# A change to a kernel

A Trainium2 kernel in raw Bass. Each change is traced through the code before it is run; then its result is given, and at the end why.

## The inputs

The reference program's inputs, by name, type and shape:

~~~text
L0_attn_x: float32 [8, 512, 128]
L0_attn_Wq: float32 [128, 128]
L0_attn_bq: float32 [128]
L0_attn_Wk: float32 [128, 128]
L0_attn_bk: float32 [128]
L0_attn_Wv: float32 [128, 128]
L0_attn_bv: float32 [128]
L0_attn_gamma: float32 [128]
L0_attn_beta: float32 [128]
L0_ffn_ln_scale: float32 [128]
L0_ffn_ln_bias: float32 [128]
L0_ffn_attn_w: float32 [128, 128]
L0_ffn_attn_b: float32 [128]
L0_ffn_gate_w: float32 [8, 128]
L0_ffn_w1: float32 [8, 128, 512]
L0_ffn_b1: float32 [8, 512]
L0_ffn_w2: float32 [8, 512, 128]
L0_ffn_b2: float32 [8, 128]
L0_ffn_next_w: float32 [128, 128]
L0_ffn_next_b: float32 [128]
~~~

## The kernel

This version passes the check below. Parts that the changes do not touch are left out, as marked.

~~~python
from contextlib import ExitStack
import concourse.bass as bass
from concourse import mybir
F32 = mybir.dt.float32
BF16 = mybir.dt.bfloat16
I32 = mybir.dt.int32
ALU = mybir.AluOpType
ACT = mybir.ActivationFunctionType
AX = mybir.AxisListType
P = 128
B, T, C = 8, 512, 128
HEADS, DH = 16, 8
E, HID = 8, 512
MB = 2
NT = B * T // P
TB = T // P
STEPS = B // MB
MT = NT // MB
GROUPS = ((0, 2 * TB), (2 * TB, NT - 2 * TB))
EC = T // 2
HC = HID // P
G = 4
NG = HEADS // G
PARTS = 3
# ... lines 25 to 27 left out
COPIES = (PARTS, 2 * PARTS - 1)
# ... lines 29 to 32 left out
class Tokens:
    def __init__(self, eng):
        self.eng, self.counts = eng, {}
    def next(self, sem, n=1):
        key = id(sem)
        count = self.counts.get(key, (sem, 0))[1] + n
        self.counts[key] = (sem, count)
        return count
    def settle(self):
        for sem, count in self.counts.values():
            self.eng.sem_inc(sem, -count)
        self.counts = {}
def rsqrt_newton(link, dve, y, t, a, steps):
    link(dve.tensor_scalar(t.bitcast(I32), a.bitcast(I32), 1, None, ALU.logical_shift_right))
    link(dve.tensor_scalar(y.bitcast(I32), t.bitcast(I32), -1, RSQRT_SEED, ALU.mult, ALU.add))
    for _ in range(steps):
        link(dve.tensor_tensor(t, y, y, ALU.mult))
        link(dve.tensor_tensor(t, t, a, ALU.mult))
        link(dve.tensor_scalar(t, t, -0.5, 1.5, ALU.mult, ALU.add))
        link(dve.tensor_tensor(y, y, t, ALU.mult))
def row_sum(link, dve, total, s16, s8, s4, s2, src):
    add = dve.tensor_tensor
    link(dve.tensor_reduce(s16, src.rearrange("p n (k l) -> p n l k", l=16), AX.X, ALU.add))
    v = s16.rearrange("p n (a b l) -> p n a b l", a=2, b=2)
    link(add(s8, v[:, :, :, 0, :], v[:, :, :, 1, :], ALU.add))
    link(add(s4, s8[:, :, 0, :], s8[:, :, 1, :], ALU.add))
    v = s4.rearrange("p n (a b) -> p n a b", b=2)
    link(add(s2, v[:, :, :, 0], v[:, :, :, 1], ALU.add))
    link(add(total, s2[:, :, 0], s2[:, :, 1], ALU.add))
# ... lines 62 to 64 left out
def build_program(nc, ctx, x, wq, wk, wv, wattn, wnext, w1, w2, cols, rows, out):
    def sb(name, shape, dt=F32, where=ctx):
        return where.enter_context(nc.sbuf_tensor(name, shape, dt))
    def sem(name):
        return ctx.enter_context(nc.semaphore(name))
    x_tiles = x.rearrange("b (n p) c -> p (b n) c", p=P)
    out_tiles = out.rearrange("b (n p) c -> p (b n) c", p=P)
    q_dram = nc.dram_tensor("q_scratch", (B, PARTS, DH, HEADS, T), BF16, kind="Internal").ap()
    k_dram = nc.dram_tensor("k_scratch", (B, 2 * PARTS - 1, DH, HEADS, T), BF16, kind="Internal").ap()
    mask_dram = nc.dram_tensor("mask_scratch", (NT, P), BF16, kind="Internal").ap()
    x_all = sb("x_all", [P, NT, C])
    xn_all = sb("xn_all", [P, NT, C])
    gate_all = sb("gate_all", [P, NT, C])
    v_all = sb("v_all", [P, NT, HEADS * VW])
    zero_all = sb("zero_all", [P, NT])
    live_all = sb("live_all", [P, NT])
    ones_b = sb("ones_b", [PARTS, T], BF16)
    ident = sb("ident", [P, P])
    ident_b = sb("ident_b", [P, P], BF16)
# ... lines 84 to 89 stand in the diff
    assert NG * G * T == 2 * E * HID == 2 * E * HC * C
    w1_sb = w1_room[:, :].rearrange("p (e h) -> p e h", e=E)
    w2_sb = w2_room[:, :].rearrange("p (e j d) -> p e j d", e=E, j=HC)
    def stack_of(room):
        return room[:, :].bitcast(BF16).rearrange("p (g h t) -> p g h t", g=NG, h=G)
# ... lines 95 to 100 stand in the diff
        src = q_dram[bass.ds(b, 1), :, :, G * g:G * g + G, :].rearrange("b p d h t -> (b p d) (h t)")
        for r in range(PARTS):
            sp.dma_start(qx[par][PARTS * DH * r:PARTS * DH * (r + 1), g].rearrange("p h t -> p (h t)"),
                         src).then_inc(stack_in[par][g], 16)
    def load_keys(sp, b, par, g):
        for r in range(PARTS):
# ... lines 107 to 121 stand in the diff
        wq_sb, wk_sb, wv_sb = s1("wq_sb", [P, C]), s1("wk_sb", [P, C]), s1("wv_sb", [P, C])
        wattn_sb, wnext_sb = s1("wattn_sb", [P, C]), s1("wnext_sb", [P, C])
        cols_sb = s1("cols_sb", [P, cols.shape[1]])
# ... lines 125 to 127 left out
        ones_p = s1("ones_p", [P, P], BF16)
        bias_rest = s1("bias_rest", [P, 2, C])
        bias_part = s1("bias_part", [P, PARTS, 2, C], BF16)
        bias_rows = s1("bias_rows", [P, 2, C], BF16)
        s16, s8, s4 = s1("s16", [P, NT, 16]), s1("s8", [P, NT, 2, 4]), s1("s4", [P, NT, 4])
        s2 = s1("s2", [P, NT, 2])
        win = s1("win", [P, NT, 4])
        small = s1("small", [P, 16, NT])
        cen, work = xn_all, gate_all
        quo = s1("quo", [P, TB, C])
        qhi = s1("qhi", [P, TB, C])
        qlo = s1("qlo", [P, TB, C])
        xl_st = s1("xl_st", [P, 2, TB, C])
        shift = s1("shift", [P, NT])
        xnT = s1("xnT", [P, 2, T])
        xlT = s1("xlT", [P, T])
        xaT = s1("xaT", [P, T])
        hid = s1("hid", [P, 2, HC, EC])
# ... lines 146 to 154 stand in the diff
        x_in = [sem(f"x_in{k}") for k in range(len(GROUPS))]
        rows_in, bias_ready = sem("rows_in"), sem("bias_ready")
        pool_self = sem("pool_self")
        w_in, w_ffn_in = sem("w_in"), sem("w_ffn_in")
        blank, consts = sem("blank"), sem("consts")
        dve_self, act_self = sem("dve_self"), sem("act_self")
        xn_ready, sums_ready = sem("xn_ready"), sem("sums_ready")
        lanes_ready, seeds_ready = sem("lanes_ready"), sem("seeds_ready")
        xl_ready = sem("xl_ready")
        trx_done, trl_done = sem("trx_done"), sem("trl_done")
        q_done, k_done, v_done = sem("q_done"), sem("k_done"), sem("v_done")
        xa_done, h_done, eo_done, next_done = sem("xa_done"), sem("h_done"), sem("eo_done"), sem("next_done")
        w2_done = sem("w2_done")
# ... lines 168 to 177 stand in the diff
        with nc.Block() as block:
            @block.sync
            def _(sp):
                for k, (t0, n) in enumerate(GROUPS):
                    sp.dma_start(x_all[:, t0:t0 + n, :], x_tiles[:, t0:t0 + n, :]).then_inc(x_in[k], 16)
                    if k == 0:
                        sp.dma_start(rows_sb[:, :, :],
                                     rows.unsqueeze(0).broadcast_to([P, 4, C])).then_inc(rows_in, 16)
                    if k == 1:
                        for dst, src in ((wq_sb, wq), (wk_sb, wk), (wattn_sb, wattn), (wv_sb, wv), (wnext_sb, wnext)):
                            sp.dma_start(dst[:, :], src).then_inc(w_in, 16)
# ... lines 189 to 192 left out
                tok = Tokens(sp)
                for i in range(B):
                    for o in range(2):
# ... lines 196 to 216 stand in the diff
                pool.memset(ident_b[:, :], 0.0).then_inc(blank, 1)
                pool.memset(causal[:, :], 0.0).then_inc(blank, 1)
                pool.memset(causalT[:, :], 0.0).then_inc(blank, 1)
# ... lines 220 to 223 left out
                for t in (ident, ident_b):
# ... lines 225 to 227 left out
                                   pattern=[[-1, P]], channel_multiplier=1).then_inc(blank, 1)
                pool.affine_select(out=causalT[:, :], in_=causalT[:, :], compare_op=ALU.is_ge, fill=-BIG, base=0,
                                   pattern=[[1, P]], channel_multiplier=-1).then_inc(blank, 1)
# ... lines 231 to 237 stand in the diff
                    ins.then_inc(pool_self, 1)
                    pool.wait_ge(pool_self, chain[0])
                pool.wait_ge(rows_in, 16)
                both = rows_sb[:, 0:2, :]
                link(pool.tensor_copy(bias_part[:, 0], both))
                link(pool.tensor_tensor(bias_rest[:, :, :], both, bias_part[:, 0], ALU.subtract))
                link(pool.tensor_copy(bias_part[:, 1], bias_rest[:, :, :]))
                link(pool.tensor_tensor(bias_part[:, 2], bias_rest[:, :, :], bias_part[:, 1], ALU.subtract))
                for p in range(PARTS):
                    on_p = slice(32 * p, 32 * p + 1)
                    link(pool.tensor_copy(bias_rows[on_p, :, :], bias_part[on_p, p]))
                pool.sem_inc(bias_ready, 1)
                tt = pool.tensor_tensor
                def second_roots(tok, group):
                    at = slice(group[0], group[0] + group[1])
                    pool.wait_ge(seeds_ready, tok.next(seeds_ready))
                    for _ in range(3):
                        link(tt(t2[:, at], y2[:, at], y2[:, at], ALU.mult))
                        link(tt(t2[:, at], t2[:, at], v2[:, at], ALU.mult))
                        link(pool.tensor_scalar(t2[:, at], t2[:, at], -0.5, 1.5, ALU.mult, ALU.add))
                        link(tt(y2[:, at], y2[:, at], t2[:, at], ALU.mult))
                def totals(tok, i):
                    at = slice(TB * i, TB * i + TB)
                    pool.wait_ge(lanes_ready, tok.next(lanes_ready))
                    v = s16[:, at, :].rearrange("p n (a b l) -> p n a b l", a=2, b=2)
                    link(tt(s8[:, at, :, :], v[:, :, :, 0, :], v[:, :, :, 1, :], ALU.add))
                    link(tt(s4[:, at, :], s8[:, at, 0, :], s8[:, at, 1, :], ALU.add))
                    v = s4[:, at, :].rearrange("p n (a b) -> p n a b", b=2)
                    link(tt(s2[:, at, :], v[:, :, :, 0], v[:, :, :, 1], ALU.add))
                    link(tt(rem[:, at], s2[:, at, 0], s2[:, at, 1], ALU.add))
                    link(pool.tensor_scalar(shift[:, at], rem[:, at], -1.0 / C, None, ALU.mult))
                    link(tt(shift[:, at], shift[:, at], y2[:, at], ALU.mult))
                    pool.sem_inc(sums_ready, 1)
                tok = Tokens(pool)
                for i in range(B):
                    if i == 0:
                        second_roots(tok, GROUPS[0])
# ... lines 275 to 280 stand in the diff
                chain = [0]
                def link(ins):
                    chain[0] += 1
# ... lines 284 to 295 stand in the diff
                                           AX.X, ALU.add))
                    link(tt(var[:, at], win[:, at, 0], win[:, at, 1], ALU.add))
                    link(tt(var[:, at], var[:, at], win[:, at, 2], ALU.add))
                    link(tt(var[:, at], var[:, at], win[:, at, 3], ALU.add))
                    link(dve.tensor_scalar(a[:, at], var[:, at], 1.0 / C, 1e-5, ALU.mult, ALU.add))
                def roots(group):
                    at = slice(group[0], group[0] + group[1])
# ... lines 303 to 306 left out
                    link(tt(sl_, s_, sh_, ALU.subtract))
                    link(tt(t_, sh_, sh_, ALU.mult))
                    link(tt(rem_, a_, t_, ALU.subtract))
                    link(tt(t_, sh_, sl_, ALU.mult))
                    link(dve.scalar_tensor_tensor(out=rem_, in0=t_, scalar=-2.0, in1=rem_, op0=ALU.mult, op1=ALU.add))
                    link(tt(t_, sl_, sl_, ALU.mult))
                    link(tt(rem_, rem_, t_, ALU.subtract))
                    link(tt(t_, rem_, y_, ALU.mult))
                    link(dve.scalar_tensor_tensor(out=s_, in0=t_, scalar=0.5, in1=s_, op0=ALU.mult, op1=ALU.add))
                    link(dve.tensor_scalar(sh_.bitcast(I32), s_.bitcast(I32), TOP12, None, ALU.bitwise_and))
                    link(tt(sl_, s_, sh_, ALU.subtract))
                    link(dve.reciprocal(r_, s_))
                    link(dve.tensor_scalar(nr_, r_, -1.0, None, ALU.mult))
                def quotients(i):
                    tiles = slice(TB * i, TB * i + TB)
                    cu, wu = cen[:, tiles, :], work[:, tiles, :]
                    link(tt(quo[:, :, :], cu, r[:, tiles].unsqueeze(2).broadcast_to([P, TB, C]), ALU.mult))
                    link(dve.tensor_scalar(qhi[:, :, :].bitcast(I32), quo[:, :, :].bitcast(I32), TOP12, None, ALU.bitwise_and))
                    link(tt(qlo[:, :, :], quo[:, :, :], qhi[:, :, :], ALU.subtract))
                    for in0, by, in1, op, dst in (
                            (qhi, sh, cu, ALU.subtract, wu), (qlo, sh, wu, ALU.add, wu),
                            (qhi, sl, wu, ALU.add, wu), (qlo, sl, wu, ALU.add, wu),
                            (wu, nr, quo, ALU.add, xn_all[:, tiles, :])):
                        for k in range(TB):
                            at = TB * i + k
                            ins = dve.scalar_tensor_tensor(out=dst[:, k, :], in0=in0[:, k, :], scalar=by[:, at:at + 1],
                                                           in1=in1[:, k, :], op0=ALU.mult, op1=op)
                        link(ins)
                    dve.sem_inc(xn_ready, 1)
                def second_seeds(group):
                    at = slice(group[0], group[0] + group[1])
                    link(dve.tensor_scalar(v2[:, at], var[:, at], 1.0 / C, None, ALU.mult))
                    link(tt(v2[:, at], v2[:, at], r[:, at], ALU.mult))
                    link(tt(v2[:, at], v2[:, at], r[:, at], ALU.mult))
                    link(dve.tensor_scalar(v2[:, at], v2[:, at], 1e-5, None, ALU.add))
                    rsqrt_newton(link, dve, y2[:, at], t2[:, at], v2[:, at], 0)
                    dve.sem_inc(seeds_ready, 1)
                def sums(i):
                    tiles = slice(TB * i, TB * i + TB)
                    dve.tensor_reduce(s16[:, tiles, :], xn_all[:, tiles, :].rearrange("p n (k l) -> p n l k", l=16),
                                      AX.X, ALU.add).then_inc(lanes_ready, 1)
                def masks():
                    dve.wait_ge(sums_ready, B)
# ... lines 350 to 373 stand in the diff
                second_seeds(GROUPS[0])
                sums(0)
# ... lines 376 to 405 stand in the diff
                        ins = act.activation(xl_st[:, i % 2, k, :], xn_all[:, TB * i + k, :], ACT.Identity,
                                             bias=shift[:, TB * i + k:TB * i + k + 1],
                                             scale=y2[:, TB * i + k:TB * i + k + 1])
                    ins.then_inc(xl_ready, 1)
                def norm_out(tok, n):
                    act.wait_ge(trx_done, tok.next(trx_done))
                    act.activation(xnT[:, n % 2, :], banks[:, TRX, :], ACT.Copy).then_inc(xnT_ready, 1)
                def second_out(tok):
                    act.wait_ge(trl_done, tok.next(trl_done))
                    act.activation(xlT[:, :], banks[:, TRL, :], ACT.Identity, bias=ln_bias,
                                   scale=ln_scale).then_inc(xlT_ready, 1)
# ... lines 417 to 431 stand in the diff
                second_out(tok)
                product_out(tok)
                for i in range(B):
# ... lines 435 to 449 stand in the diff
                            if j % 2 == 0:
                                act.wait_ge(h_done, tok.next(h_done))
                            ins = act.activation(hid[:, h, j, :],
                                                 banks[:, bank + j // 2, EC * (j % 2):EC * (j % 2) + EC],
# ... lines 454 to 465 stand in the diff
                        ins = act.activation(eoT[:, EC * h:EC * h + EC], banks[:, XB, EC * h:EC * h + EC],
                                             ACT.Identity, bias=b2[2 * n + h])
                    ins.then_inc(eoT_ready, 1)
# ... lines 469 to 475 stand in the diff
                pe.wait_ge(w_in, 16 * 6)
                pe.wait_ge(consts, 2)
                def normed(tok, i):
                    pe.wait_ge(xn_ready, tok.next(xn_ready))
                    for k in range(TB):
                        ins = pe.transpose(banks[:, TRX, P * k:P * k + P], xn_all[:, TB * i + k, :], ident[:, :])
                    ins.then_inc(trx_done, 1)
                def second_normed(tok, i):
                    pe.wait_ge(xl_ready, tok.next(xl_ready))
                    for k in range(TB):
                        ins = pe.transpose(banks[:, TRL, P * k:P * k + P], xl_st[:, i % 2, k, :], ident[:, :])
                    ins.then_inc(trl_done, 1)
                def attn_product(tok, n):
                    pe.wait_ge(xlT_ready, tok.next(xlT_ready))
                    mm(banks[:, XB, :], wattn_sb[:, :], xlT[:, :], start=True, stop=False)
                    pe.wait_ge(xnT_ready, tok.next(xnT_ready))
                    mm(banks[:, XB, :], ident[:, :], xnT[:, n % 2, :], start=False, stop=True).then_inc(xa_done, 1)
# ... lines 493 to 496 left out
                def bias_first(row):
                    return mm(banks[:, VB, :], ones_p[:, :],
                              bias_rows[:, row:row + 1, :].broadcast_to([P, TB, C]), start=True, stop=False)
                def next_product():
                    pe.wait_ge(eoT_ready, tok.next(eoT_ready))
                    bias_first(1).then_inc(w2_done, 1)
                    for k in range(TB):
                        ins = mm(banks[:, VB, P * k:P * k + P], eoT[:, P * k:P * k + P], wnext_sb[:, :],
                                 start=False, stop=(k == TB - 1))
                    ins.then_inc(next_done, 1)
                for i in range(B):
                    n = i % STEPS
                    xT = xnT[:, n % 2, :]
                    mm(banks[:, QB, :], wq_sb[:, :], xT, start=True, stop=True).then_inc(q_done, 1)
                    mm(banks[:, KB, :], wk_sb[:, :], xT, start=True, stop=True).then_inc(k_done, 1)
                    pe.wait_ge(vb_free, tok.next(vb_free))
                    if i == 0:
                        pe.wait_ge(bias_ready, 1)
                    bias_first(0)
                    for k in range(TB):
# ... lines 517 to 522 stand in the diff
                    for h in range(2):
                        bank = H0B if h == 0 else QB
                        if h == 1:
                            pe.wait_ge(vb_free, tok.next(vb_free))
                        for j in range(HC):
                            ins = mm(banks[:, bank + j // 2, EC * (j % 2):EC * (j % 2) + EC],
                                     w1_sb[:, 2 * n + h, P * j:P * j + P], xaT[:, EC * h:EC * h + EC],
# ... lines 530 to 539 stand in the diff
                            ins = mm(banks[:, XB, EC * h:EC * h + EC], w2_sb[:, 2 * n + h, j, :],
                                     hid[:, h, j, :], start=(j == 0), stop=(j == HC - 1))
                    ins.then_inc(eo_done, 1)
                    if i < B - 1:
# ... lines 544 to 546 left out
                    if i < B - 1:
                        attn_product(tok, i + 1)
    with ExitStack() as two:
        def s2b(name, shape, dt=F32):
            return sb(name, shape, dt, two)
# ... lines 552 to 558 stand in the diff
        vg = s2b("vg", [P, NG, TB, G, VP])
        pt = s2b("pt", [P, PT0[TB]])
        mx = s2b("mx", [P, 2, G, TB])
        mneg = s2b("mneg", [P, 2, G * TB])
        mparts = s2b("mparts", [P, 2, P], BF16)
        mT = s2b("mT", [PARTS * G * TB, 2, P], BF16)
        ots = s2b("ots", [P, T])
        rec = s2b("rec", [P, TB, G, 2])
        att = s2b("att", [P, TB, C])
        res = s2b("res", [P, TB, C])
        seed = s2b("seed", [P, 2, TB])
# ... lines 570 to 580 stand in the diff
            "mparts_ready", "mt_done", "mT_ready", "misc_free"))
        st_done, exp_done, p_free = sem("st_done"), sem("exp_done"), sem("p_free")
        ot_done, ots_ready, otr_done = sem("ot_done"), sem("ots_ready"), sem("otr_done")
# ... lines 584 to 589 stand in the diff
            def _(sp):
                def maxima(tok, par, g):
                    sp.wait_ge(mT_ready, tok.next(mT_ready))
                    sp.dma_start(qx[par][MROW + 1:STACK, g].rearrange("p h (n t) -> p (h n) t", t=P),
                                 mT[:, g % 2, :]).then_inc(mrow_in[g % 2], 16)
# ... lines 595 to 601 stand in the diff
                        if g < NG - 1:
                            maxima(tok, par, g + 1)
                        elif not last:
                            maxima(tok, 1 - par, 0)
                        if not last:
                            load(b + 1, 1 - par, g)
                        if g == 3 and not first:
                            store(tok, b - 1)
                    if last:
# ... lines 611 to 615 left out
                def store(tok, b):
# ... lines 617 to 619 left out
                    sp.sem_inc(out_free, 1)
                tok = Tokens(sp)
                maxima(tok, 0, 0)
                for b in range(B):
                    batch(tok, b)
            @block.gpsimd
            def _(pool):
                pool.sem_inc(out_free, 1)
                tt = pool.tensor_tensor
                chain = [0]
                def link(ins):
                    chain[0] += 1
                    ins.then_inc(pool_self, 1)
                    pool.wait_ge(pool_self, chain[0])
                def maxima(tok, u):
                    pool.wait_ge(mx_ready, tok.next(mx_ready))
                    part = [mparts[:, u % 2, G * TB * p:G * TB * (p + 1)] for p in range(PARTS)]
                    link(pool.tensor_scalar(mneg[:, 0], mx[:, u % 2].rearrange("p h n -> p (h n)"), -1.0, None, ALU.mult))
                    link(pool.tensor_copy(part[0], mneg[:, 0]))
                    link(tt(mneg[:, 1], mneg[:, 0], part[0], ALU.subtract))
                    link(pool.tensor_copy(part[1], mneg[:, 1]))
                    tt(part[2], mneg[:, 1], part[1], ALU.subtract).then_inc(mparts_ready, 1)
                def values_in(b, g):
                    pool.tensor_copy(vg[:, g, :, :, VW * (g % 2):VW * (g % 2 + 1)],
                                     v_all[:, b * TB:b * TB + TB, G * VW * g:G * VW * (g + 1)].rearrange(
                                         "p n (h w) -> p n h w", w=VW))
                def normalise(tok):
                    var, y = seed[:, 0], seed[:, 1]
                    pool.wait_ge(stats_ready, tok.next(stats_ready))
                    for _ in range(3):
                        link(tt(newton[:, :], y, y, ALU.mult))
                        link(tt(newton[:, :], newton[:, :], var, ALU.mult))
                        link(pool.tensor_scalar(newton[:, :], newton[:, :], -0.5, 1.5, ALU.mult, ALU.add))
                        link(tt(y, y, newton[:, :], ALU.mult))
# ... lines 654 to 672 stand in the diff
                    for g in range(NG):
                        if not (last and g >= NG - 2):
                            maxima(tok, g + 2)
                        if g == 0 and not first:
                            values_in(b, NG - 1)
                        if g > 0 and not last:
                            values_in(b + 1, g - 1)
# ... lines 680 to 687 stand in the diff
                    values_in(0, g)
                link(pool.memset(mparts[:, :, :], 0.0))
                tok = Tokens(pool)
                for u in range(2):
                    maxima(tok, u)
                for b in range(B):
                    batch(tok, b)
            @block.vector
            def _(dve):
                chain = [0]
                def link(ins):
                    chain[0] += 1
                    ins.then_inc(dve_self, 1)
                    dve.wait_ge(dve_self, chain[0])
                tt = dve.tensor_tensor
                def chunk(tok, u, c):
                    q, heads = SCHUNKS[c]
                    w = P * (q + 1)
                    dve.wait_ge(s_done, tok.next(s_done))
                    ins = dve.tensor_reduce(mx[:, u % 2, heads[0]:heads[-1] + 1, q],
                                            banks[:, S0 + c % RING, 0:w * len(heads)].rearrange(
                                                "p (h k) -> p h k", k=w), AX.X, ALU.max)
                    if c + 1 < len(SCHUNKS):
                        ins.then_inc(s_free, 1)
                    else:
                        link(ins)
                        dve.sem_inc(s_free, 1)
                        dve.sem_inc(mx_ready, 1)
                def attended(tok, b, pair):
                    dve.wait_ge(otr_done, tok.next(otr_done))
                    v = banks[:, MISC, :].rearrange("p (n j w) -> p n j w", n=TB, j=G)[:, :, :, 0:VP].rearrange(
# ... lines 719 to 728 left out
                    dve.sem_inc(misc_free, 1)
                def last_rows():
# ... lines 731 to 733 left out
                    for k in range(0, TB, 2):
# ... lines 735 to 739 left out
                        link(tt(res[:, two, :], res[:, two, :], mix[:, 0, two, :], ALU.mult))
                        tt(mixed[:, two, :], res[:, two, :], mix[:, 1, two, :], ALU.add).then_inc(half_out, 1)
                def batch_stats(tok, b, piece):
                    if piece == 0:
                        dve.wait_ge(res_free, tok.next(res_free))
                        link(tt(res[:, :, :], att[:, :, :], xn_all[:, bass.ds(b * TB, TB), :], ALU.add))
# ... lines 746 to 753 left out
                    if piece == 3:
                        link(dve.tensor_scalar(seed[:, 0], aggr[:, :, 1], 1e-8, None, ALU.add))
                        rsqrt_newton(link, dve, seed[:, 1], bits[:, :], seed[:, 0], 0)
                        dve.sem_inc(stats_ready, 1)
                def batch(tok, b):
                    first, last = b == 0, b == B - 1
                    for g in range(NG):
                        for c in range(NCH):
                            if not (last and g >= NG - 2):
# ... lines 763 to 765 left out
                            if not first:
# ... lines 767 to 770 left out
                                        batch_stats(tok, b - 1, piece)
                    if last:
                        attended(tok, b, 1)
# ... lines 774 to 781 stand in the diff
                tok = Tokens(dve)
                for u in range(2):
                    for c in range(NCH):
                        chunk(tok, u, c)
                for b in range(B):
                    batch(tok, b)
            @block.scalar
            def _(act):
                def maxima(tok, u):
                    act.wait_ge(mt_done, tok.next(mt_done))
                    act.activation(mT[:, u % 2, :], banks[:, MISC, :].bitcast(BF16)[0:PARTS * G * TB, 0:P],
                                   ACT.Copy).then_inc(act_self, 1)
# ... lines 794 to 799 stand in the diff
                def weights(k, h0, nh):
                    n = T - P * k
                    return pt[:, PT0[k] + h0 * n:PT0[k] + (h0 + nh) * n]
                def batch(tok, b):
                    first, last = b == 0, b == B - 1
                    for g in range(NG):
                        for j, (k, heads) in enumerate(KCHUNKS):
# ... lines 807 to 809 left out
                            act.activation(weights(k, heads[0], len(heads)),
                                           banks[:, ST0 + j % RING, 0:(T - P * k) * len(heads)],
                                           ACT.Exp, scale=SCALE).then_inc(exp_done, 1)
                            if j == 3 and g % 2 == 0 and not (first and g == 0):
# ... lines 814 to 822 stand in the diff
                for b in range(B):
                    batch(tok, b)
            @block.tensor
            def _(pe):
                mm = pe.matmul
                def chunk(tok, par, u, c):
                    q, heads = SCHUNKS[c]
                    g, w = u % NG, P * (q + 1)
                    by = par if u < NG else 1 - par
                    pe.wait_ge(s_free, tok.next(s_free))
                    for i, h in enumerate(heads):
                        o = banks[:, S0 + c % RING, w * i:w * i + w]
                        mm(o, qx[by][0:MROW + 1, g, h, P * q:P * q + P], kx[by][0:MROW + 1, g, h, 0:w],
                           start=True, stop=False)
                        ins = mm(o[:, w - P:w], ident_b[:, :], causal[:, :], start=False, stop=True)
                    ins.then_inc(s_done, 1)
                def maxima(tok, u):
                    pe.wait_ge(mparts_ready, tok.next(mparts_ready))
                    pe.wait_ge(misc_free, tok.next(misc_free))
                    pe.transpose(banks[:, MISC, :].bitcast(BF16)[:, 0:P], mparts[:, u % 2],
                                 ident_b[:, :]).then_inc(mt_done, 1)
                def keys(tok, par, g, j):
                    k, heads = KCHUNKS[j]
                    n = T - P * k
                    pe.wait_ge(exp_done, tok.next(exp_done))
                    for i, h in enumerate(heads):
                        o = banks[:, ST0 + j % RING, n * i:n * i + n]
                        mm(o, kx[par][0:STACK, g, h, P * k:P * k + P], qx[par][0:STACK, g, h, P * k:T],
                           start=True, stop=False)
                        ins = mm(o[:, 0:P], ident_b[:, :], causalT[:, :], start=False, stop=True)
                    ins.then_inc(st_done, 1)
                def values(g, k):
                    n = T - P * k
# ... lines 856 to 866 left out
                def batch(tok, b):
                    par, first, last = b % 2, b == 0, b == B - 1
# ... lines 869 to 894 left out
                    if last:
                        pe.wait_ge(exp_done, tok.next(exp_done, RING))
# ... lines 897 to 901 left out
                for u in range(2):
                    pe.wait_ge(stack_in[0][u], tok.next(stack_in[0][u], UNIT_DMAS))
# ... lines 904 to 935 left out
~~~

## The check

Each version is built for the chip and then run in the instruction-level simulator with its race detector on. The run must end, and the outputs must be finite and agree with the reference within bounds. A version can fail by a data race, a semaphore race, a deadlock, NaN or inf, wrong values, a read of memory that it has not written, or a refusal by the build. The simulator fills memory that was never written with NaN and refuses most reads of bytes that still belong to an earlier tile.

## Change 1, to the kernel above

~~~diff
--- before.py
+++ after.py
@@ -84,6 +84,7 @@
     causal = sb("causal", [P, P], BF16)
     causalT = sb("causalT", [P, P], BF16)
     rows_sb = sb("rows_sb", [P, 4, C])
+    half = sb("half", [P, 2, C])
     STACK = MROW + 1 + PARTS
     UNIT_DMAS = 16 * (2 * PARTS + 1)
     w1_room, w2_room = sb("w1_room", [P, E * HID]), sb("w2_room", [P, E * HC * C])
@@ -95,6 +96,7 @@
     q_own, k_own = sb("q_own", [P, E * HID]), sb("k_own", [P, E * HID])
     qx, kx = [stack_of(q_own), stack_of(w1_room)], [stack_of(k_own), stack_of(w2_room)]
     stack_in = [[sem(f"stack_in{par}_{g}") for g in range(NG)] for par in range(2)]
+    mask_in = sem("first_mask_in")
     ones_in = [sem("ones_in_even"), sem("ones_in_odd")]
     banks = ctx.enter_context(nc.psum_tensor("banks", [P, 8, 512], F32))
     def load_queries(sp, b, par, g):
@@ -107,15 +109,17 @@
             src = k_dram[bass.ds(b, 1), r:r + PARTS, :, G * g:G * g + G, :].rearrange("b p d h t -> (b p d) (h t)")
             sp.dma_start(kx[par][PARTS * DH * r:PARTS * DH * (r + 1), g].rearrange("p h t -> p (h t)"),
                          src).then_inc(stack_in[par][g], 16)
-    def load_mask(sp, b, par, g):
+    def load_mask(sp, b, par, g, done):
         src = mask_dram[bass.ds(b * TB, TB), :].rearrange("n t -> (n t)")
         sp.dma_start(kx[par][MROW:MROW + 1, g],
-                     src.unsqueeze(0).unsqueeze(0).broadcast_to([1, G, T])).then_inc(stack_in[par][g], 16)
+                     src.unsqueeze(0).unsqueeze(0).broadcast_to([1, G, T])).then_inc(done, 16)
     def load_ones(sp, par):
         sp.dma_start(qx[par][MROW:MROW + 1].rearrange("p g h t -> p (g h) t"),
                      ones_b[0:1, :].unsqueeze(1).broadcast_to([1, HEADS, T])).then_inc(ones_in[par], 16)
         sp.dma_start(kx[par][MROW + 1:STACK].rearrange("p g h t -> p (g h) t"),
                      ones_b[:, :].unsqueeze(1).broadcast_to([PARTS, HEADS, T])).then_inc(ones_in[par], 16)
+    RING = 3
+    S0, ST0, OT, MISC = 0, RING, 2 * RING, 2 * RING + 1
     with ExitStack() as one:
         def s1(name, shape, dt=F32):
             return sb(name, shape, dt, one)
@@ -146,9 +150,7 @@
         eoT = s1("eoT", [P, T])
         full = s1("full", [P, 2, T])
         rest = s1("rest", [P, 2, T])
-        parts = s1("parts", [P, 2, PARTS, T], BF16)
-        gel = s1("gel", [P, T])
-        tah = s1("tah", [P, T])
+        parts = s1("parts", [P, 2, 2, PARTS, T], BF16)
         mask_b = s1("mask_b", [P, NT], BF16)
         maskT = s1("maskT", [NT, P], BF16)
         TRX, TRL, QB, KB, VB, XB, H0B = range(7)
@@ -168,10 +170,10 @@
         xnT_ready, xlT_ready = sem("xnT_ready"), sem("xlT_ready")
         split_ready, mid_ready = sem("split_ready"), sem("mid_ready")
         hid_ready, eoT_ready = sem("hid_ready"), sem("eoT_ready")
-        tah_ready, vb_free = sem("tah_ready"), sem("vb_free")
+        vb_free = sem("vb_free")
         rest_ready, low_ready = sem("rest_ready"), sem("low_ready")
-        xaT_ready, gate_done = sem("xaT_ready"), sem("gate_done")
-        parts_out = [sem("q_parts_out"), sem("k_parts_out")]
+        xaT_ready = sem("xaT_ready")
+        parts_out = [[sem(f"q_parts_out{s}"), sem(f"k_parts_out{s}")] for s in range(2)]
         mask_ready, maskT_done, maskT_ready, mask_out = (sem(n) for n in (
             "mask_ready", "maskT_done", "maskT_ready", "mask_out"))
         mean, var, a, y, t, s, sh, sl, r, nr, rem, v2, y2, t2 = (small[:, k, :] for k in range(14))
@@ -196,21 +198,17 @@
                         sp.wait_ge(low_ready, tok.next(low_ready))
                         for k in range(COPIES[o]):
                             dst = (q_dram, k_dram)[o][i:i + 1, k].rearrange("b d h t -> (b h) d t")
-                            sp.dma_start(dst, parts[:, o, k % PARTS, :]).then_inc(parts_out[o], 16)
+                            sp.dma_start(dst, parts[:, i % 2, o, k % PARTS, :]).then_inc(parts_out[i % 2][o], 16)
                     if i == 1:
                         load_ones(sp, 0)
                     if 2 <= i < 2 + NG:
                         load_queries(sp, 0, 0, i - 2)
                         load_keys(sp, 0, 0, i - 2)
-                sp.wait_ge(maskT_ready, 1)
-                sp.dma_start(mask_dram, maskT[:, :]).then_inc(mask_out, 16)
-                sp.wait_ge(mask_out, 16)
-                for g in range(NG):
-                    load_mask(sp, 0, 0, g)
                 sp.wait_ge(w2_done, B)
                 load_ones(sp, 1)
                 for o in range(2):
-                    sp.wait_ge(parts_out[o], 16 * COPIES[o] * (B + 1))
+                    for s in range(2):
+                        sp.wait_ge(parts_out[s][o], 16 * COPIES[o] * (B // 2 + 1))
             @block.gpsimd
             def _(pool):
                 pool.memset(ident[:, :], 0.0).then_inc(blank, 1)
@@ -231,7 +229,6 @@
                 pool.memset(v_all[:, :, :], 1.0).then_inc(blank, 1)
                 pool.wait_ge(blank, 12)
                 pool.sem_inc(consts, 2)
-                pool.sem_inc(gate_done, 1)
                 chain = [0]
                 def link(ins):
                     chain[0] += 1
@@ -275,6 +272,14 @@
                     if i == 2:
                         second_roots(tok, GROUPS[1])
                     totals(tok, i)
+                pool.wait_ge(maskT_ready, 1)
+                pool.dma_start(mask_dram, maskT[:, :]).then_inc(mask_out, 16)
+                pool.wait_ge(mask_out, 16)
+                for g in range(NG):
+                    load_mask(pool, 0, 0, g, mask_in)
+                pool.wait_ge(mask_in, 16 * NG)
+                for g in range(NG):
+                    pool.sem_inc(stack_in[0][g], 16)
                 pool.sem_inc(blank, -12)
             @block.vector
             def _(dve):
@@ -284,12 +289,15 @@
                     ins.then_inc(dve_self, 1)
                     dve.wait_ge(dve_self, chain[0])
                 tt = dve.tensor_tensor
+                def means(group):
+                    at = slice(group[0], group[0] + group[1])
+                    xg = x_all[:, at, :]
+                    row_sum(link, dve, mean[:, at], s16[:, at, :], s8[:, at, :, :], s4[:, at, :], s2[:, at, :], xg)
+                    link(dve.tensor_scalar(mean[:, at], mean[:, at], 1.0 / C, None, ALU.mult))
                 def variances(group):
                     t0, n = group
                     at = slice(t0, t0 + n)
                     xg = x_all[:, at, :]
-                    row_sum(link, dve, mean[:, at], s16[:, at, :], s8[:, at, :, :], s4[:, at, :], s2[:, at, :], xg)
-                    link(dve.tensor_scalar(mean[:, at], mean[:, at], 1.0 / C, None, ALU.mult))
                     link(tt(cen[:, at, :], xg, mean[:, at].unsqueeze(2).broadcast_to([P, n, C]), ALU.subtract))
                     link(tt(work[:, at, :], cen[:, at, :], cen[:, at, :], ALU.mult))
                     link(dve.tensor_reduce(win[:, at, :], work[:, at, :].rearrange("p n (w k) -> p n w k", k=32),
@@ -350,24 +358,19 @@
                     link(dve.tensor_scalar(zero_all[:, :], rem[:, :], 0.0, None, ALU.is_equal))
                     link(dve.tensor_scalar(live_all[:, :], zero_all[:, :], -1.0, 1.0, ALU.mult, ALU.add))
                     dve.tensor_scalar(mask_b[:, :], zero_all[:, :], -BIG, None, ALU.mult).then_inc(mask_ready, 1)
-                def rests(tok):
+                def rests(tok, i):
                     for o in range(2):
                         dve.wait_ge(split_ready, tok.next(split_ready))
-                        link(tt(rest[:, o, :], full[:, o, :], parts[:, o, 0, :], ALU.subtract))
+                        link(tt(rest[:, o, :], full[:, o, :], parts[:, i % 2, o, 0, :], ALU.subtract))
                         dve.sem_inc(rest_ready, 1)
-                def lows(tok):
+                def lows(tok, i):
                     for o in range(2):
                         dve.wait_ge(mid_ready, tok.next(mid_ready))
-                        link(tt(parts[:, o, 2, :], rest[:, o, :], parts[:, o, 1, :], ALU.subtract))
+                        link(tt(parts[:, i % 2, o, 2, :], rest[:, o, :], parts[:, i % 2, o, 1, :], ALU.subtract))
                         dve.sem_inc(low_ready, 1)
-                def gate(tok, i):
-                    dve.wait_ge(tah_ready, tok.next(tah_ready))
-                    link(dve.scalar_tensor_tensor(out=gate_all[:, TB * i:TB * i + TB, :].rearrange("p n c -> p (n c)"),
-                                                  in0=tah[:, :], scalar=1.0, in1=gel[:, :],
-                                                  op0=ALU.add, op1=ALU.mult))
-                    dve.sem_inc(gate_done, 1)
                 tok = Tokens(dve)
                 dve.wait_ge(x_in[0], 16)
+                means(GROUPS[0])
                 variances(GROUPS[0])
                 roots(GROUPS[0])
                 quotients(0)
@@ -376,30 +379,36 @@
                 quotients(1)
                 sums(1)
                 dve.wait_ge(x_in[1], 16)
-                rests(tok)
+                rests(tok, 0)
+                means(GROUPS[1])
+                lows(tok, 0)
                 variances(GROUPS[1])
-                lows(tok)
+                rests(tok, 1)
                 roots(GROUPS[1])
+                lows(tok, 1)
                 for i in range(2, B):
                     quotients(i)
-                    rests(tok)
+                    if i > 2:
+                        rests(tok, i - 1)
                     if i == 2:
                         second_seeds(GROUPS[1])
                     sums(i)
-                    gate(tok, i - 2)
-                    lows(tok)
+                    if i > 2:
+                        lows(tok, i - 1)
                 masks()
-                rests(tok)
-                gate(tok, B - 2)
-                lows(tok)
-                gate(tok, B - 1)
+                rests(tok, B - 1)
+                lows(tok, B - 1)
+                link(dve.memset(banks[:, OT, :], 0.0))
+                dve.wait_ge(rows_in, 16)
+                link(dve.tensor_scalar(half[:, :, :], rows_sb[:, 2:4, :], 0.5, None, ALU.mult))
             @block.scalar
             def _(act):
                 act.wait_ge(w_in, 16 * 6)
                 act.wait_ge(consts, 1)
                 act.sem_inc(vb_free, 1)
-                act.sem_inc(parts_out[0], 16 * COPIES[0])
-                act.sem_inc(parts_out[1], 16 * COPIES[1])
+                for s in range(2):
+                    act.sem_inc(parts_out[s][0], 16 * COPIES[0])
+                    act.sem_inc(parts_out[s][1], 16 * COPIES[1])
                 def second_norm(tok, i):
                     act.wait_ge(sums_ready, tok.next(sums_ready))
                     for k in range(TB):
@@ -417,15 +426,12 @@
                 def product_out(tok):
                     act.wait_ge(xa_done, tok.next(xa_done))
                     act.activation(xaT[:, :], banks[:, XB, :], ACT.Identity, bias=attn_b).then_inc(xaT_ready, 1)
-                def gelu_out(tok, last):
+                def gelu_out(tok, i):
                     act.wait_ge(next_done, tok.next(next_done))
-                    act.wait_ge(gate_done, tok.next(gate_done))
-                    act.activation(gel[:, :], banks[:, VB, :], ACT.Gelu).then_inc(act_self, 1)
-                    act.wait_ge(act_self, tok.next(act_self))
-                    act.sem_inc(vb_free, 1)
-                    if not last:
+                    act.activation(gate_all[:, TB * i:TB * i + TB, :].rearrange("p n c -> p (n c)"), banks[:, VB, :],
+                                   ACT.Gelu).then_inc(vb_free, 1)
+                    if i < B - 1:
                         product_out(tok)
-                    act.activation(tah[:, :], gel[:, :], ACT.Tanh, scale=0.5).then_inc(tah_ready, 1)
                 tok = Tokens(act)
                 norm_out(tok, 0)
                 second_norm(tok, 0)
@@ -435,15 +441,20 @@
                     n, last = i % STEPS, i == B - 1
                     for o, bias, done in ((0, bq, q_done), (1, bk, k_done)):
                         act.wait_ge(done, tok.next(done))
-                        act.wait_ge(parts_out[o], tok.next(parts_out[o], 16 * COPIES[o]))
+                        stored = parts_out[i % 2][o]
+                        act.wait_ge(stored, tok.next(stored, 16 * COPIES[o]))
                         act.activation(full[:, o, :], banks[:, QB + o, :], ACT.Relu, bias=bias)
-                        act.activation(parts[:, o, 0, :], banks[:, QB + o, :], ACT.Relu,
+                        act.activation(parts[:, i % 2, o, 0, :], banks[:, QB + o, :], ACT.Relu,
                                        bias=bias).then_inc(split_ready, 1)
                     act.wait_ge(v_done, tok.next(v_done))
                     at = slice(TB * i, TB * i + TB)
                     act.activation(v_all[:, at, :].rearrange("p n (h w) -> p n h w", w=VW)[:, :, :, 0:DH],
                                    banks[:, VB, :].rearrange("p (n h d) -> p n h d", n=TB, d=DH),
                                    ACT.Relu).then_inc(vb_free, 1)
+                    if last:
+                        act.wait_ge(maskT_done, 1)
+                        act.activation(maskT[:, :], banks[:, TRX, :].bitcast(BF16)[0:NT, 0:P],
+                                       ACT.Copy).then_inc(maskT_ready, 1)
                     for h in range(2):
                         bank = H0B if h == 0 else QB
                         for j in range(HC):
@@ -454,12 +465,8 @@
                                                  ACT.Gelu, bias=b1[2 * n + h][j])
                         ins.then_inc(hid_ready, 1)
                         act.wait_ge(rest_ready, tok.next(rest_ready))
-                        act.activation(parts[:, h, 1, :], rest[:, h, :], ACT.Copy).then_inc(mid_ready, 1)
-                    if last:
-                        act.wait_ge(maskT_done, 1)
-                        act.activation(maskT[:, :], banks[:, TRX, :].bitcast(BF16)[0:NT, 0:P],
-                                       ACT.Copy).then_inc(maskT_ready, 1)
-                    else:
+                        act.activation(parts[:, i % 2, h, 1, :], rest[:, h, :], ACT.Copy).then_inc(mid_ready, 1)
+                    if not last:
                         second_norm(tok, i + 1)
                     act.wait_ge(eo_done, tok.next(eo_done))
                     for h in range(2):
@@ -469,7 +476,7 @@
                     if not last:
                         second_out(tok)
                         norm_out(tok, i + 1)
-                    gelu_out(tok, last)
+                    gelu_out(tok, i)
             @block.tensor
             def _(pe):
                 mm = pe.matmul
@@ -517,6 +524,10 @@
                         ins = mm(banks[:, VB, P * k:P * k + P], xT[:, P * k:P * k + P], wv_sb[:, :],
                                  start=False, stop=(k == TB - 1))
                     ins.then_inc(v_done, 1)
+                    if i == B - 1:
+                        pe.wait_ge(mask_ready, 1)
+                        pe.transpose(banks[:, TRX, :].bitcast(BF16)[0:NT, 0:P], mask_b[:, :],
+                                     ident_b[:, :]).then_inc(maskT_done, 1)
                     pe.wait_ge(xaT_ready, tok.next(xaT_ready))
                     if i == 0:
                         pe.wait_ge(w_ffn_in, 32)
@@ -530,10 +541,6 @@
                                      start=True, stop=True)
                             if j % 2 == 1:
                                 ins.then_inc(h_done, 1)
-                    if i == B - 1:
-                        pe.wait_ge(mask_ready, 1)
-                        pe.transpose(banks[:, TRX, :].bitcast(BF16)[0:NT, 0:P], mask_b[:, :],
-                                     ident_b[:, :]).then_inc(maskT_done, 1)
                     for h in range(2):
                         pe.wait_ge(hid_ready, tok.next(hid_ready))
                         for j in range(HC):
@@ -552,7 +559,7 @@
         SCHUNKS = ([(3, (h,)) for h in range(G)] + [(2, (h,)) for h in range(G)]
                    + [(1, (0, 1)), (1, (2, 3)), (0, (0, 1)), (0, (2, 3))])
         KCHUNKS = [(TB - 1 - q, heads) for q, heads in SCHUNKS]
-        NCH, RING = len(SCHUNKS), 3
+        NCH = len(SCHUNKS)
         assert NCH % RING == 0
         PT0 = [sum(G * (T - P * i) for i in range(k)) for k in range(TB + 1)]
         VP = 2 * VW
@@ -570,11 +577,10 @@
         newton = s2b("newton", [P, TB])
         mix = s2b("mix", [P, 2, TB, C])
         mixed = s2b("mixed", [P, TB, C])
-        half = s2b("half", [P, 2, C])
+        gate = s2b("gate", [P, TB, C])
         stats = s2b("stats2", [P, TB, 6])
         aggr = s2b("aggr2", [P, TB, 2])
         bits = s2b("bits", [P, TB])
-        S0, ST0, OT, MISC = 0, RING, 2 * RING, 2 * RING + 1
         mrow_in = [sem("mrow_in0"), sem("mrow_in1")]
         s_done, s_free = sem("s_done"), sem("s_free")
         mparts_ready, mt_done, mT_ready, misc_free = (sem(n) for n in (
@@ -584,6 +590,7 @@
         dve_self, act_self, pool_self = sem("dve_self2"), sem("act_self2"), sem("pool_self2")
         mx_ready, stats_ready, res_free, out_ready, out_stored, out_free = (sem(n) for n in (
             "mx_ready", "stats_ready", "res_free", "out_ready", "out_stored", "out_free"))
+        tanh_ready, gate_free = sem("tanh_ready"), sem("gate_free")
         factors_ready, half_out = sem("factors_ready"), sem("half_out")
         with nc.Block() as block:
             @block.sync
@@ -595,7 +602,7 @@
                 def load(b, par, g):
                     load_queries(sp, b, par, g)
                     load_keys(sp, b, par, g)
-                    load_mask(sp, b, par, g)
+                    load_mask(sp, b, par, g, stack_in[par][g])
                 def batch(tok, b):
                     par, first, last = b % 2, b == 0, b == B - 1
                     for g in range(NG):
@@ -654,19 +661,25 @@
                     link(tt(mix[:, 0], res[:, :, :], aggr[:, :, 0:1].broadcast_to([P, TB, C]), ALU.subtract))
                     link(tt(mix[:, 1], mix[:, 0], y.unsqueeze(2).broadcast_to([P, TB, C]), ALU.mult))
                     pool.sem_inc(res_free, 1)
+                def gate_in(tok, b):
+                    gel = gate_all[:, b * TB:b * TB + TB, :]
+                    pool.wait_ge(tanh_ready, tok.next(tanh_ready))
+                    link(tt(gate[:, :, :], gate[:, :, :], gel, ALU.mult))
+                    link(tt(gate[:, :, :], gate[:, :, :], gel, ALU.add))
                 def mix_out(tok, b):
                     at = bass.ds(b * TB, TB)
                     link(tt(mix[:, 0], mix[:, 1], half[:, 0:1, :].broadcast_to([P, TB, C]), ALU.mult))
                     link(tt(mix[:, 1], mix[:, 0], half[:, 1:2, :].broadcast_to([P, TB, C]), ALU.add))
-                    link(tt(mix[:, 0], mix[:, 1], gate_all[:, at, :], ALU.mult))
+                    link(tt(mix[:, 0], mix[:, 1], gate[:, :, :], ALU.mult))
+                    pool.sem_inc(gate_free, 1)
                     pool.wait_ge(out_free, tok.next(out_free))
                     tt(mixed[:, :, :], mix[:, 0], x_all[:, at, :], ALU.add).then_inc(out_ready, 1)
                 def last_factors(tok, b):
                     at = bass.ds(b * TB, TB)
-                    link(tt(mix[:, 1], gate_all[:, at, :], half[:, 1:2, :].broadcast_to([P, TB, C]), ALU.mult))
+                    link(tt(mix[:, 1], gate[:, :, :], half[:, 1:2, :].broadcast_to([P, TB, C]), ALU.mult))
                     link(tt(mix[:, 1], mix[:, 1], x_all[:, at, :], ALU.add))
                     pool.wait_ge(out_free, tok.next(out_free))
-                    link(tt(mix[:, 0], gate_all[:, at, :], half[:, 0:1, :].broadcast_to([P, TB, C]), ALU.mult))
+                    link(tt(mix[:, 0], gate[:, :, :], half[:, 0:1, :].broadcast_to([P, TB, C]), ALU.mult))
                     pool.sem_inc(factors_ready, 1)
                 def batch(tok, b):
                     first, last = b == 0, b == B - 1
@@ -680,8 +693,10 @@
                         if g == 1 and not first:
                             normalise(tok)
                         if g == 2 and not first:
+                            gate_in(tok, b - 1)
                             mix_out(tok, b - 1)
                     if last:
+                        gate_in(tok, b)
                         last_factors(tok, b)
                 link(pool.memset(vg[:, :, :, :, :], 0.0))
                 for g in range(NG):
@@ -774,8 +789,6 @@
                         for piece in range(3):
                             batch_stats(tok, b, piece)
                         last_rows()
-                link(dve.tensor_scalar(half[:, :, :], rows_sb[:, 2:4, :], 0.5, None, ALU.mult))
-                link(dve.memset(banks[:, OT, :], 0.0))
                 dve.sem_inc(s_free, RING)
                 dve.sem_inc(res_free, 1)
                 dve.sem_inc(misc_free, 1)
@@ -794,6 +807,10 @@
                     act.wait_ge(act_self, tok.next(act_self))
                     act.sem_inc(mT_ready, 1)
                     act.sem_inc(misc_free, 1)
+                def tanh_of(tok, b):
+                    act.wait_ge(gate_free, tok.next(gate_free))
+                    act.activation(gate[:, :, :], gate_all[:, b * TB:b * TB + TB, :], ACT.Tanh,
+                                   scale=0.5).then_inc(tanh_ready, 1)
                 def output(tok):
                     act.wait_ge(ot_done, tok.next(ot_done))
                     act.activation(ots[:, :], banks[:, OT, :], ACT.Copy).then_inc(ots_ready, 1)
@@ -814,9 +831,14 @@
                                 output(tok)
                             if j == 3 and not (last and g == NG - 1):
                                 maxima(tok, g + 1)
+                            if (g, j) == (1, 9) and not first:
+                                tanh_of(tok, b - 1)
+                            if (g, j) == (3, 9) and last:
+                                tanh_of(tok, b)
                     if last:
                         output(tok)
                 act.sem_inc(exp_done, RING)
+                act.sem_inc(gate_free, 1)
                 act.sem_inc(p_free, 3)
                 tok = Tokens(act)
                 maxima(tok, 0)
~~~

### Trace

1. Hunks in order.
 - `half` becomes global.
 - `mask_in` is added, and `load_mask` takes a semaphore.
 - `RING`, `S0`, `ST0`, `OT` and `MISC` move up.
 - `parts` gains a two-way set index; `gel` and `tah` go.
 - `parts_out` becomes four semaphores; `tah_ready` and `gate_done` go.
 - SP stores from `parts[:, i % 2, o]`. The first mask store and loads move to the Pool queue.
 - DVE splits `means` from `variances`, re-times `rests`/`lows`, drops `gate`, and adds the bank `OT` memset and `half`.
 - ACT writes Gelu straight into `gate_all`. The mask transpose moves earlier on PE and ACT.
 - Block two gains `gate`, `tanh_ready`, `gate_free`, `tanh_of` and `gate_in`.

2. Space in block one, taking `VW` as 9. Persistent tensors, `half` included, come to about 138,752 B per partition. Block-one tensors come to about 62,088 B, with `parts` at 2·2·3·512·2 = 12,288. The total is about 200,800 B. The Trainium skill's SBUF page gives about 208 KiB (212,992 B) usable. Growth is 6144 + 1024 − 4096 = 3072 B. Block two grows by 2048 B on a smaller total. Space holds.

3. `parts_out` values for q (`COPIES[0]` = 3, 48 per trip). ACT adds 48 to each set. Trip 0 waits set 0 ≥ 48 and trip 1 waits set 1 ≥ 48, both met by the seed. Trip 2 waits set 0 ≥ 96, which needs all of trip 0's stores. Trip 6 waits 192. Trip 2's own stores cannot help that wait, since they follow `low_ready` of trip 2. SP's last wait is 48·(4+1) = 240 = seed + 4 trips. For k it is 80·5 = 400. The counts agree.

4. Does `load_queries(sp, 0, 0, 0)` at i = 2 read `q_dram[0]` before it is stored? SP has passed `low_ready` of trip 2. That follows DVE `lows(2)`, then ACT's `mid_ready`, and ACT passed `wait_ge(stored, ...)` of 96 and 160 for set 0 before it. Those are the batch-0 stores. The shorter history is still enough.

5. Buffers of the split. `full[:, o]` is rewritten in trip i+1 after ACT has passed both `rest_ready` waits of trip i. `rest` is rewritten by `rests(i+1)`, after `lows(i)` passed `mid_ready`, on every DVE path: 0, 0, 1, 1, then 2..7. `parts[:, i % 2, o, 1]` and `[.., 2]` are written only after ACT's `stored` wait of that trip. All are ordered.

6. Can the new DVE order deadlock?
 - `rests(0)` needs split 0; `lows(0)` needs mid 0.
 - `rests(1)` needs ACT trip 1, which needs `xn_ready` 2 and `sums_ready` 2. Both come from `quotients(1)`/`sums(1)` issued earlier.
 - `lows(1)` needs mid 1, which ACT reaches before `second_norm(tok, 2)`. `sums(2)` then follows.
 - At i = 3, `quotients(3)`, `rests(2)`, `sums(3)`, `lows(2)`: ACT's `second_norm(3)` follows its mids of trip 2, which need only `rests(2)`.
 - At the end, `lows(6)` needs ACT trip 6, then `masks()` runs.
 PE's `normed` calls are partly in lines left out; the printed ACT order puts `norm_out(i + 1)` at the trip's end. No cycle appears.

7. Mask path. PE trip 7 waits `mask_ready` before the hidden matmuls. `masks()` needs `sums_ready` 8 and nothing from ACT trip 7. The transpose overwrites `TRX`, last read by `norm_out(7)`. PE passed that `xnT_ready` in `attn_product(tok, 7)`. ACT copies after `maskT_done`, and Pool waits `maskT_ready` after its totals.

8. Pool DMAs. The store is followed by `wait_ge(mask_out, 16)`, which the DMA page of the Trainium skill requires before a dependent DMA. Four loads give `mask_in` 64, waited in full. Then `sem_inc(stack_in[0][g], 16)` brings 6·16 + 16 = 112 = `UNIT_DMAS`. Both sides are BF16, so any DMA queue may carry them. Row `MROW` of `k_own` is disjoint from the rows `load_ones` and `load_keys` fill. `maskT` is no longer being read when its scope ends.

9. SP no longer waits for the mask before `load_ones(sp, 1)`. Those writes hit `w1_room` and `w2_room`. `wait_ge(w2_done, B)` is met by the eighth `bias_first(1)`, after every use of w1 and w2 on the PE queue, whose matmuls complete in program order.

10. `work` is `gate_all`: does ACT's direct Gelu write clash with DVE? `variances(GROUPS[1])` touches tiles 8..31. `gelu_out(0)` and `gelu_out(1)` touch 0..7, after `quotients(0)` and `quotients(1)` through `xn_ready`, `trx_done` and `xnT_ready`. For i ≥ 2, the write to tiles 4i..4i+3 follows `quotients(i)` by the same chain. Later DVE work is on other tiles. Group 1 `means` uses slices 8..31 of `s16`, `s8`, `s4` and `s2`, while Pool's totals 0 and 1 use 0..7.

11. Removed `gate_done` and `act_self` waits guarded `gel`/`tah`, which are gone. `vb_free` now rides on the Gelu itself, so completion of the VB read releases the bank. There are still two increments per trip plus the seed, for two waits per trip.

12. `dve.memset(banks[:, OT, :], 0.0)` in block one hits bank 6, which is `H0B`. The last user is trip 7, h = 0: PE writes, then ACT reads after `h_done`. The h = 0 `mid_ready` activation follows those reads on ACT's strict FIFO, and `lows(tok, B - 1)` waits it. h = 1 uses banks 2 and 3, eo bank 5, next bank 4. Nothing later in block one uses bank 6. The has_written bits were last changed by the same matmuls as before. fp32 output is legal.

13. `half` is written after `rows_in` 16 and a link, and read in block two past the block end, so it has a writer before the first reader.

14. `gate_free` values: seed 1. `tanh_of(b-1)` for b = 1..7 waits 1..7; `mix_out(0..6)` raises it to 8; `tanh_of(7)` at (3, 9) waits 8. Could ACT stall Pool there? `mix_out(6)` runs at Pool g == 2 of batch 7, and needs `tanh_of(6)`, already issued at (1, 9), and the stats. The DVE piece schedule (767-770) is left out, but it feeds `normalise` at g == 1 and the printed waits depend on earlier ACT outputs. `gate_free` is raised before the `out_free` wait, so the store does not enter.

15. `gate_in` waits `tanh_ready` 1..8, eight producers for eight consumers. It is linked, and gives tanh·gel + gel, equal to (tanh + 1)·gel. All operands are fp32 SBUF, legal for Pool. `last_factors` reads `gate` after the final `gate_in`, with no later write.

16. Weighing: no count, order or space fault is found. The riskiest access is the early memset of bank 6, closed by `dve.wait_ge(mid_ready, ...)` inside `lows(tok, B - 1)`. The next is the direct write to `gate_all`, closed by `xn_ready`. The remaining doubt lies in unseen PE and DVE lines. The forecast is a pass.

Verdict before the run: it passes the check (chance of passing: 86 in 100).

### Result

The version passed the check.

## Why change 1 passed

A near version failed with a semaphore race:

~~~text
SemaphoreRace: Activation (I-1095) waits for semaphore $147 q_parts_out >= 144, which can be met by SP (I-64) (incremented it to 112), SP (I-65) (incremented it to 128), SP (I-66) (incremented it to 144) and also by SP (I-74) (incremented it to 160), SP (I-75) (incremented it to 176), SP (I-76) (incremented it to 192): on hardware the wait may pass after either.
~~~

From that version to this one:

~~~diff
--- before.py
+++ after.py
@@ -174,5 +174,5 @@
         rest_ready, low_ready = sem("rest_ready"), sem("low_ready")
         xaT_ready = sem("xaT_ready")
-        parts_out = [sem("q_parts_out"), sem("k_parts_out")]
+        parts_out = [[sem(f"q_parts_out{s}"), sem(f"k_parts_out{s}")] for s in range(2)]
         mask_ready, maskT_done, maskT_ready, mask_out = (sem(n) for n in (
             "mask_ready", "maskT_done", "maskT_ready", "mask_out"))
@@ -199,5 +199,5 @@
                         for k in range(COPIES[o]):
                             dst = (q_dram, k_dram)[o][i:i + 1, k].rearrange("b d h t -> (b h) d t")
-                            sp.dma_start(dst, parts[:, i % 2, o, k % PARTS, :]).then_inc(parts_out[o], 16)
+                            sp.dma_start(dst, parts[:, i % 2, o, k % PARTS, :]).then_inc(parts_out[i % 2][o], 16)
                     if i == 1:
                         load_ones(sp, 0)
@@ -208,5 +208,6 @@
                 load_ones(sp, 1)
                 for o in range(2):
-                    sp.wait_ge(parts_out[o], 16 * COPIES[o] * (B + 2))
+                    for s in range(2):
+                        sp.wait_ge(parts_out[s][o], 16 * COPIES[o] * (B // 2 + 1))
             @block.gpsimd
             def _(pool):
@@ -406,6 +407,7 @@
                 act.wait_ge(consts, 1)
                 act.sem_inc(vb_free, 1)
-                act.sem_inc(parts_out[0], 2 * 16 * COPIES[0])
-                act.sem_inc(parts_out[1], 2 * 16 * COPIES[1])
+                for s in range(2):
+                    act.sem_inc(parts_out[s][0], 16 * COPIES[0])
+                    act.sem_inc(parts_out[s][1], 16 * COPIES[1])
                 def second_norm(tok, i):
                     act.wait_ge(sums_ready, tok.next(sums_ready))
@@ -440,5 +442,6 @@
                     for o, bias, done in ((0, bq, q_done), (1, bk, k_done)):
                         act.wait_ge(done, tok.next(done))
-                        act.wait_ge(parts_out[o], tok.next(parts_out[o], 16 * COPIES[o]))
+                        stored = parts_out[i % 2][o]
+                        act.wait_ge(stored, tok.next(stored, 16 * COPIES[o]))
                         act.activation(full[:, o, :], banks[:, QB + o, :], ACT.Relu, bias=bias)
                         act.activation(parts[:, i % 2, o, 0, :], banks[:, QB + o, :], ACT.Relu,
~~~

The riskiest count is ACT's wait before it overwrites `parts[:, i % 2, o]`. In trip 2 it must mean that trip 0's three q stores have finished.

The near version had one semaphore per `o`, the one for q seeded with 2·48 = 96. `q_parts_out >= 144` then needed any 48 more. Both trip 0's stores (I-64 to I-66, to 144) and trip 1's (I-74 to I-76, to 192) could be in flight. The message says the wait may pass after either.

Here `then_inc(parts_out[i % 2][o], 16)` gives each half its own semaphore. Set 0 starts at 48 and trip 2 waits for 96, which only trip 0's q stores can supply. Trip 2's stores are issued after its `low_ready`, hence after that ACT wait. Trip 1's stores go to set 1. For k the step is 80 and the wait 160.

The rule is in the message, and the Trainium skill's DMA page gives the hardware ground: two DMAs in flight that share a semaphore can fill each other's count, so each in-flight slot needs its own.

The trace in hindsight. Step 3 decided it: it counted each set apart, with waits of 48, 96 and 192 for q and 240 at the end, tied trip 2's wait to trip 0's stores, and excluded trip 2's own stores. It did not say that trip 1's stores would make a shared count ambiguous. Step 2 assumed `VW` as 9, and its block-one total depends on the width of `cols`, which is not printed. Step 8 relies on the unseen value of `MROW`, step 6 on left-out PE calls, step 14 on left-out DVE lines. The pass settles these for the build and the simulator; no chip run is shown. Step 16 ranked the bank 6 memset as riskiest, while the near version broke at `parts_out`.

To carry over. When a buffer stored by DMA is doubled, check that each half has its own completion semaphore: on one shared count, the newer half's stores can satisfy the wait meant for the older half, unless they are ordered after that wait or after the older half's stores have completed.
